# A change to a kernel

A Trainium2 kernel in raw Bass. Each change is traced through the code before it is run; then its result is given, and at the end why.

## The kernel

This version passes the check below. Parts that the changes do not touch are left out, as marked.

~~~python
from contextlib import ExitStack
import concourse.bass as bass
from concourse import mybir
P = 128
ALU = mybir.AluOpType
ACT = mybir.ActivationFunctionType
AX = mybir.AxisListType
F32 = mybir.dt.float32
BF16 = mybir.dt.bfloat16
I32 = mybir.dt.int32
RMAX = bass.bass_isa.ReduceOp.max
class Steps:
    def __init__(self, sem):
        self.sem, self.base, self.n = sem, 0, 0
# ... lines 15 to 19 left out
def metaformer(nc, x, offw, offb, dcnw, wgat, att_s, att_d, b_gat, ln_g, ln_b, w1, b1, w2, b2, edges, out,
               general_always=False):
    B, C, H, W = x.shape
    HW = H * W
    M = B * HW
    NT = M // P
    TB = HW // P
    K = 9
    NOFF = 3 * K
    HEADS, NE = att_s.shape
# ... lines 30 to 35 left out
    NSEG = EC // SEG
    CAP = 56
    PCAP = 16
    PICKED = 104
    OWN = 56
    REST = 96
    SUB = 10
    NSUB = NT // 4
    PC = SUB * NSUB
    ROW = HEADS + HEADS * (NE + 1)
    VAL = HEADS * (NE + 1)
    LO = 64
    assert PC == OWN + REST // 4 and EC % SEG == 0 and NSEG * 2 == NT and M == LO * LO and NE == 4
    with ExitStack() as ctx:
        def sb(name, shape, dt=F32):
            return ctx.enter_context(nc.sbuf_tensor(name, shape, dt))
        def sem(name):
            return ctx.enter_context(nc.semaphore(name))
# ... lines 54 to 57 left out
        lo_rows = nc.dram_tensor("lo_rows", [PC, P], BF16)
# ... lines 59 to 66 left out
        def late(shape):
# ... lines 68 to 71 left out
            assert late_at[0] <= B * PH * PW
# ... lines 73 to 80 left out
        assert CELLS == 2 * YI
# ... lines 82 to 89 left out
        NSC, NST = 6912, 2 * K * C
        scratch = sb("scratch", [P, NSC])
        samp = scratch[:, NSC - NST:].rearrange("p (u k c) -> p u k c", u=2, k=K)
        ident = sb("ident", [P, P])
# ... lines 94 to 105 left out
        PARTS = 2
        CODES = PARTS * P
        GROUPS = NT // PARTS
# ... lines 109 to 111 left out
        edge_ring = scratch[:, 2048:2048 + RING * 2 * SEG].bitcast(I32).rearrange("p (r s e) -> p r s e", r=RING, s=2)
# ... lines 113 to 119 left out
        dve_gate = sb("dve_gate", [P, 64])
# ... lines 121 to 131 left out
        pairs1 = sb("pairs1", [P, NSEG * PCAP])
        pairs2 = sb("pairs2", [P, PICKED + 8])
        lost = sb("lost", [P, 2])
        pk_i = sb("pk_i", [P, 6, PC], I32)
        pk_src = sb("pk_src", [P, PC], I32)
        pk_row = sb("pk_row", [P, PC])
        pk_lo = sb("pk_lo", [P, PC], BF16)
        pk_lo_f = sb("pk_lo_f", [P, OWN])
        lo_digits = sb("lo_digits", [P // 2, P], BF16)
        pk_code = sb("pk_code", [P, PC])
        pk_hi = sb("pk_hi", [P, PC])
        pk_group = sb("pk_group", [P, PC])
        pk_void = sb("pk_void", [P, PC])
        pk_bound = sb("pk_bound", [P, 2, PC])
        pk_out = sb("pk_out", [P, 2, PC])
# ... lines 147 to 169 left out
        val = scratch[:, PAIRS:PAIRS + 2 * SUB * VAL].rearrange("p (u c v) -> p u c v", u=2, v=VAL)
        hi_hot = scratch[:, PAIRS + 2 * SUB * VAL:PAIRS + 2 * SUB * (VAL + NT)].rearrange("p (u c i) -> p u c i", u=2, i=NT)
        assert VAL + NT <= P // 2
        NR = 10
        code_hot = arena[:, AFTER:AFTER + NR * CODES].rearrange("p (r l) -> p r l", r=NR)
        assert SUB % NR == 0
        SPREAD = PAIRS + 2 * SUB * (VAL + NT)
        spread = scratch[:, SPREAD:SPREAD + NR * GROUPS * VAL].rearrange("p (r i v) -> p r i v", r=NR, i=GROUPS)
        GROUP = SPREAD + NR * GROUPS * VAL
        group_hot = scratch[:, GROUP:GROUP + 2 * SUB * GROUPS].rearrange("p (u c i) -> p u c i", u=2, i=GROUPS)
        assert GROUP + 2 * SUB * GROUPS <= 6656
        hid = scratch[:, 0:2048].rearrange("p (f t) -> p f t", f=4)
        wins_flat = scratch[:, PAIRS:PAIRS + NT * NE * NE]
        lost_to = scratch[:, PAIRS + NT * NE * NE:PAIRS + NT * NE * (NE + 2)].rearrange("p (n i e) -> p n i e", n=2, i=NT)
# ... lines 184 to 188 left out
        cmp = scratch[:, 6656:6912].rearrange("p (n i) -> p n i", n=8)
# ... lines 190 to 193 left out
        g_lohi = sb("g_lohi", [P, 2, GC])
        beta_mean = sb("beta_mean", [P, NE])
        act_gate = sb("act_gate", [P, 4])
        off_sb = arena[:, 0:NT * NOFF].rearrange("p (t c) -> p t c", c=NOFF)
        TK = NT * K
        OROWS = 8
        NCH = H // OROWS
        col_sums = scratch[:, NSC - 2 * OROWS * W - NOFF:NSC - NOFF].rearrange("p (u f) -> p u f", u=2)
        add_taps = scratch[:, NSC - NOFF:NSC]
        (py, px, cy, cx, hy0, hy1, hx0, hx1, mask) = (
            arena[:, NT * NOFF + n * TK:NT * NOFF + (n + 1) * TK].rearrange("p (t k) -> p t k", k=K) for n in range(9))
        (cy_i, cx_i, by_i, bx_i) = (
            arena[:, NT * NOFF + (9 + n) * TK:NT * NOFF + (10 + n) * TK].bitcast(I32).rearrange("p (t k) -> p t k", k=K)
            for n in range(4))
        at = AFTER + NR * CODES
        bigf = arena[:, at:at + NT * VAL]
        big = bigf[:, :].rearrange("p (i h f) -> p i h f", h=HEADS, f=NE + 1)
        at += NT * VAL
        rest = scratch[0:32, 4096:4096 + 4 * (PICKED - OWN)]
        rest_top = scratch[0:32, 4096 + 4 * (PICKED - OWN):4096 + 4 * (PICKED - OWN) + REST + 8]
        dst_part = arena[:, at:at + 4 * NT * HEADS].rearrange("p (c h i) -> p c h i", c=4, i=NT)
        turned_keys = [scratch[:, 4096 + n * SEG:4096 + (n + 1) * SEG].bitcast(I32) for n in range(2)]
        POOL_CONST = 8
        UNITS = NE * NSUB
# ... lines 218 to 224 stand in the diff
            bounds = []
            for k, z in ((c0 + BLOCK, 4.5), (c0 + 1, -4.5)):
                rank = k * (1.0 - 1.0 / (9.0 * k) + z / (3.0 * k ** 0.5)) ** 3
                bounds.append(min(max(int((1.0 - rank / 64.0) * GROUPS), 0), GROUPS - 1))
            return bounds[0], bounds[1] + 1
        def step_window(s):
            bounds = [window(c) for c in range(s * SUB, (s + 1) * SUB)]
# ... lines 232 to 237 stand in the diff
        w_in, offw_in = sem("w_in"), sem("offw_in")
        ident_ready, ring_ready, pad_ready, add_ready = (sem(n) for n in ("ident_ready", "ring_ready", "pad_ready",
                                                                          "add_ready"))
        cols_done, cols_copied = sem("cols_done"), sem("cols_copied")
        e_in = [sem(f"e_in{r}") for r in range(RING)]
        pool_step = sem("pool_step")
        x_turned, x_copied = sem("x_turned"), sem("x_copied")
        var_ready, root_done = sem("var_ready"), sem("root_done")
        general_known = sem("general_known")
        g_rows_in = [[sem(f"general_{n}_in{u}") for n in ("src", "dst")] for u in range(2)]
        (g_step, g_free, g_edges_in, g_idx, g_lg, g_ex, g_spread, g_used, g_sums, g_gate) = (
            sem("general_" + n) for n in ("step", "free", "edges_in", "idx", "lg", "ex", "spread", "used", "sums",
                                          "gate"))
        normed, n_turned, n_copied = sem("normed"), sem("n_turned"), sem("n_copied")
        cells_out = [sem(f"cells_out{b}") for b in range(B)]
        off_done, off_read, mask_done = sem("off_done"), sem("off_read"), sem("mask_done")
        dve = sem("dve")
        sampled = sem("sampled")
        cells_in = [sem(f"cells_in{s}") for s in range(6)]
        scaled_a, scaled_v, turned, samp_ready, conv_done, conv_read = (
            sem(n) for n in ("scaled_a", "scaled_v", "turned", "samp_ready", "conv_done", "conv_read"))
        hot_ready, hist_done = sem("hot_ready"), sem("hist_done")
        hist_copied, hist_read = sem("hist_copied"), sem("hist_read")
        t_normed, t_turned, t_copied = sem("t_normed"), sem("t_turned"), sem("t_copied")
        shift_ready, t_normed_a, w_att_ready = sem("shift_ready"), sem("t_normed_a"), sem("w_att_ready")
        proj_done, proj_read, rows_ready, rows_out = (sem(n) for n in ("proj_done", "proj_read", "rows_ready", "rows_out"))
        amax_ready, amax_done, last_done = sem("amax_ready"), sem("amax_done"), sem("last_done")
        pair_idx_ready, pair_used = sem("pair_idx_ready"), sem("pair_used")
# ... lines 266 to 272 stand in the diff
        up_done, hid_ready, down_done, y_ready = sem("up_done"), sem("hid_ready"), sem("down_done"), sem("y_ready")
        sums_done = sem("sums_done")
        gates_ready, outputs_weighed, second_weighed = sem("gates_ready"), sem("outputs_weighed"), sem("second_weighed")
        dn_ready, dn_exp = sem("dn_ready"), sem("dn_exp")
        sc_ready, sc_exp = sem("sc_ready"), sem("sc_exp")
        res_ready, res_turned, res_copied, res_out = (sem(n) for n in ("res_ready", "res_turned", "res_copied", "res_out"))
        block = ctx.enter_context(nc.Block())
        PARAMS = [(offb_sb[:, :], offb.partition_broadcast(P)), (dcnw_sb[:, :, :], dcnw), (wgat_sb[:, 0:HE], wgat),
                  (w1_sb[:, :, :], w1.rearrange("e d f -> d e f")),
                  (w2_sb[:, :, :, :], w2.rearrange("e (f p) d -> p e f d", p=P)),
                  (b1_sb[:, :, :], b1),
                  (b2_sb[:, :, :], b2.partition_broadcast(P))]
        PARAMS += [(small[:, n, :], v.partition_broadcast(P)) for n, v in enumerate(
            (att_s.rearrange("h e -> (h e)"), att_d.rearrange("h e -> (h e)"), b_gat, ln_g, ln_b))]
        @block.sync
        def _(sp):
            for b in range(B):
                sp.dma_start(chan[:, b * HW:(b + 1) * HW], x[b].rearrange("c h w -> c (h w)")).then_inc(x_in[b], 16)
            sp.wait_ge(pad_ready, 1)
            sp.dma_start(offw_sb[:, :, 0:NOFF], offw).then_inc(offw_in, 16)
            for dst, src in PARAMS:
                sp.dma_start(dst, src).then_inc(w_in, 16)
            for b in range(B):
                sp.wait_ge(normed, b + 1)
                n = b * TB
                sp.dma_start(cells[b][:, 0:C].rearrange("(i p) c -> p i c", p=P), n_tok[:, n:n + TB, :]).then_inc(cells_out[b], 16)
                sp.dma_start(cells[b][P - W:HW - W, C:2 * C].rearrange("(i p) c -> p i c", p=P), n_tok[:, n + 1:n + TB, :])\
                    .then_inc(cells_out[b], 16)
                sp.dma_start(cells[b][0:P - W, C:2 * C], n_tok[W:P, n, :]).then_inc(cells_out[b], 16)
            def segment(it):
                if it >= RING:
                    sp.wait_ge(hot_ready, it - RING + 1)
                for s in range(2):
                    sp.dma_start(edge_ring[:, it % RING, s, :],
                                 edges[s].rearrange("(p e) -> p e", p=P)[:, it * SEG:(it + 1) * SEG]).then_inc(e_in[it % RING], 16)
            def rows(b):
                sp.wait_ge(rows_ready, b + 1)
                i = slice(b * TB, (b + 1) * TB)
                r = slice(b * HW, (b + 1) * HW)
                sp.dma_start(src_rows[r, :].rearrange("(i p) c -> p i c", p=P), trow[:, i, :]).then_inc(rows_out, 16)
                sp.dma_start(dst_rows[r, :].rearrange("(i p) c -> p i c", p=P), a_dst[:, i, :]).then_inc(rows_out, 16)
# ... lines 314 to 316 left out
                segment(it)
            rows(2)
            sp.wait_ge(picked, 1)
            for q in range(4):
                n = PICKED - OWN
                sp.dma_start(rest[:, q * n:(q + 1) * n], pairs2[32 * q:32 * q + 32, OWN:PICKED]).then_inc(rest_in, 16)
            def digits_in(p):
                sp.dma_start(lo_all[:, p % 2, :],
                             lo_rows[p * SUB:(p + 1) * SUB].rearrange("c p -> (c p)").partition_broadcast(P))\
                    .then_inc(lo_in[p % 2], 16)
            early = OWN // SUB
            sp.wait_ge(digits_copied, 1)
            sp.dma_start(lo_rows[0:early * SUB], lo_digits[0:early * SUB, :]).then_inc(lo_out, 16)
            sp.wait_ge(lo_out, 16)
# ... lines 331 to 344 stand in the diff
                digits_in(p)
            sp.wait_ge(general_known, 1)
            general = sp.value_load(general_i[0:1, 0:1], min_val=0, max_val=1)
            with sp.If(general == 1):
                with sp.Fori(0, EC // GC) as it:
                    sp.wait_ge(g_free, it + 1)
                    for s in range(2):
                        sp.dma_start(g_edge[:, s, :], edges[s].rearrange("(p e) -> p e", p=P)[:, bass.ds(it * GC, GC)])\
                            .then_inc(g_edges_in, 16)
            for g in range(NT // 4):
                sp.wait_ge(res_copied, g + 1)
                b, h = divmod(g, TB // 4)
                sp.dma_start(out[b].rearrange("c h w -> c (h w)")[:, h * 512:(h + 1) * 512],
                             chan[:, g * 512:(g + 1) * 512]).then_inc(res_out, 16)
            sp.wait_ge(res_out, 16 * (NT // 4))
        @block.gpsimd
        def _(pool):
            st = Steps(pool_step)
            st.add(nc.gpsimd.memset(ident[:, :], 0.0))
            pool.wait_ge(pool_step, st.now())
            nc.gpsimd.affine_select(out=ident[:, :], in_=ident[:, :], compare_op=ALU.not_equal, fill=1.0,
# ... lines 366 to 373 left out
            st.add(nc.gpsimd.iota(part_i[:, 0:1], [[0, 1]], base=0, channel_multiplier=1))
            st.add(nc.gpsimd.iota(by_i, [[0, B], [P // W, TB], [1, 3], [0, 3]], base=-1, channel_multiplier=0))
            st.add(nc.gpsimd.iota(bx_i, [[0, NT], [0, 3], [1, 3]], base=-1, channel_multiplier=0))
            st.add(nc.gpsimd.iota(lanes[:, :, :], [[4, LO // 4], [1, 4]], base=0, channel_multiplier=0,
                                  allow_small_or_imprecise_dtypes=True))
            assert st.n == POOL_CONST, st.n
            for c in range(0, PC, BLOCK):
                lo, hi = window(c)
                nc.gpsimd.memset(pk_bound[:, 0, c:c + BLOCK], float(lo))
                ins = nc.gpsimd.memset(pk_bound[:, 1, c:c + BLOCK], float(hi - 1))
            ins.then_inc(bounds_ready, 1)
            for t in range(NT):
                u = t % 2
                if t % TB == 0:
# ... lines 388 to 395 stand in the diff
                            bass.IndirectOffsetOnAxis(ap=idx_i[:, t, k:k + 1], axis=0))\
                            .then_inc(cells_in[3 * u + g], 16)
            pool.wait_ge(amax_ready, 1)
            nc.gpsimd.partition_all_reduce(amax[:, :], amax_p[:, :], P, RMAX).then_inc(amax_done, 1)
            pool.wait_ge(rows_out, 32 * B)
            for p in range(NSUB):
                u = p % GOT
                if p == 0:
                    pool.wait_ge(pair_idx_ready, 1)
                if p * SUB < OWN <= (p + 1) * SUB - 1:
                    pool.wait_ge(pair_idx_ready, 2)
                if p >= GOT:
                    pool.wait_ge(pair_used, p - GOT + 1)
                for c in range(SUB):
                    j = p * SUB + c
                    if j >= LEAD:
                        pool.wait_ge(spread_used, NR + j - LEAD + 1)
# ... lines 413 to 415 left out
            pool.wait_ge(lost_ready, 1)
            nc.gpsimd.partition_all_reduce(lost_all[:, :], lost[:, 0:1], P, RMAX).then_inc(lost_done, 1)
            pool.wait_ge(general_known, 1)
            general = pool.value_load(general_i[0:1, 0:1], min_val=0, max_val=1)
            with pool.If(general == 1):
                nc.gpsimd.memset(pool_gate[:, 0:2], 0.0).then_inc(g_gate, 1)
                with pool.Fori(0, EC // GC // 2) as it:
                    for u in range(2):
                        pool.wait_ge(g_idx, 2 * it + u + 1)
                        pool.wait_ge(g_gate, 2 * it + u + 1)
                        nc.gpsimd.tensor_tensor(pool_gate[:, 0:1], ident[:, 0:1], ident[:, 1:2], ALU.add).then_inc(g_gate, 1)
# ... lines 427 to 439 left out
        def _(pe):
            pe.wait_ge(ident_ready, 1)
            for b in range(B):
                pe.wait_ge(x_in[b], 16)
                for h in range(2):
# ... lines 445 to 447 left out
                    for q in range(4):
                        t = 4 * g + q
                        mm = nc.tensor.transpose(banks[6 + g % 2][:, q * P:(q + 1) * P], chan[:, t * P:(t + 1) * P], ident[:, :])
# ... lines 451 to 462 left out
            for b in range(B):
                pe.wait_ge(normed, b + 1)
                for h in range(2):
# ... lines 466 to 468 left out
                    for q in range(4):
                        mm = nc.tensor.transpose(banks[2 + g % 2][:, q * P:(q + 1) * P], n_tok[:, 4 * g + q, :], ident[:, :])
# ... lines 471 to 487 left out
            def turn(m):
# ... lines 489 to 491 left out
                for j in range(3):
                    for c in range(4):
                        mm = nc.tensor.matmul(banks[m % 2][:, j * P:(j + 1) * P], cell[:, t % 2, 3 * g + j, c, :], ident[:, :],
                                              is_transpose=True, start=(c == 0), stop=(c == 3))
                mm.then_inc(turned, 1)
            def weigh(m):
                t, g = divmod(m, 3)
                pe.wait_ge(samp_ready, m + 1)
                if g == 0 and t >= 2:
                    pe.wait_ge(conv_read, t - 1)
                for k in range(3 * g, 3 * g + 3):
                    mm = nc.tensor.matmul(banks[2 + t % 2][:, 0:C], samp[:, t % 2, k, :], dcnw_sb[:, k, :],
                                          start=(k == 0), stop=(k == K - 1))
                if g == 2:
                    mm.then_inc(conv_done, 1)
# ... lines 507 to 523 left out
            def turn_tokens(b, h, bank):
                for q in range(4):
                    mm = nc.tensor.transpose(banks[bank][:, q * P:(q + 1) * P], t_norm[b][:, 4 * h + q, :], ident[:, :])
# ... lines 527 to 534 left out
            def up(n, f):
                s, e = divmod(n, NE)
                pe.wait_ge(t_copied, s + 1)
                if n >= 1:
                    pe.wait_ge(hid_ready, NF * (n - 1) + f + 1)
                nc.tensor.matmul(banks[4 + f][:, :], w1_sb[:, e, f * P:(f + 1) * P], chan[:, s * 512:(s + 1) * 512],
                                 start=True, stop=True).then_inc(up_done, 1)
            def down(n):
                e = n % NE
                pe.wait_ge(hid_ready, NF * n + NF)
                if n >= 1:
                    pe.wait_ge(y_ready, n)
                for q in range(4):
                    for f in range(NF):
                        mm = nc.tensor.matmul(banks[6][:, q * C:(q + 1) * C],
                                              hid[:, (n % 2) * NF + f, q * P:(q + 1) * P], w2_sb[:, e, f, :],
                                              start=(f == 0), stop=(f == NF - 1))
                mm.then_inc(down_done, 1)
            pe.wait_ge(w_att_ready, 1)
            for m in range(3 * NT):
                turn(m)
                if m > 0:
                    weigh(m - 1)
                if m % 6 in HIST_SLOTS:
                    count_edges(m // 6, *HIST_SLOTS[m % 6])
# ... lines 560 to 565 stand in the diff
                if b >= 0 and m % 24 == 7:
                    pe.wait_ge(t_normed, b + 1)
                    pe.wait_ge(hist_read, 4 * (b + 1) + 1)
                    turn_tokens(b, 0, 7)
                if b >= 0 and m % 24 == 8:
                    pe.wait_ge(t_copied, 2 * b + 1)
                    turn_tokens(b, 1, 7)
# ... lines 573 to 582 stand in the diff
            nc.tensor.transpose(banks[2][0:early, 0:P], pk_lo_f[:, 0:early], ident[:, :]).then_inc(digits_turned, 1)
            up(n0 + 1, 0)
            up(n0 + 1, 1)
            pe.wait_ge(t_normed, B)
# ... lines 587 to 592 stand in the diff
            sum_part = [banks[0][:, 0:half], banks[1][:, 0:half]]
# ... lines 594 to 600 stand in the diff
            hv = hist_sb[:, :].rearrange("l (i h) -> l h i", h=2)
            for h in range(2):
                nc.tensor.matmul(banks[7][:, ROW:ROW + NT], fold[:, h, :], hv[:, h, :], start=(h == 0), stop=(h == 1))
            pe.wait_ge(rows_ready, B)
            nc.tensor.matmul(banks[7][:, 0:ROW], last_row[:, :], trow[:, NT - 1, :], start=True, stop=True)\
                .then_inc(last_done, 1)
            def dst_logits(p):
                pe.wait_ge(lo_ready, p + 1)
# ... lines 609 to 615 stand in the diff
                    for c in range(c0, c1):
                        at = (c - c0) * P
                        mm = nc.tensor.matmul(banks[(2, 3, 7)[g]][:, at:at + n], lo_turned[:, p % 2, c, :],
                                              a_dst_heads[:, :, i0:i0 + n // HEADS], start=True, stop=True)
                    mm.then_inc(dst_done, 1)
            def add_pairs(s, u, e, last=False):
                for col in QUARTER[e]:
                    pe.wait_ge(spread_ready, SUB * s + col + 1)
                    r = (s * SUB + col) % NR
                    lo, hi = window(s * SUB + col)
                    for q in range(PARTS):
# ... lines 627 to 647 stand in the diff
            general = pe.value_load(general_i[0:1, 0:1], min_val=0, max_val=1)
            with pe.If(general == 1):
                for h in range(2):
                    mm = nc.tensor.matmul(sum_part[h], zero_f[:, 0:P], zero_f[:, 0:half], start=True, stop=False)
                mm.then_inc(g_used, NR)
                with pe.Fori(0, EC // GC) as it:
                    for col in range(GC):
                        pe.wait_ge(g_spread, GC * it + col + 1)
                        for q in range(PARTS):
                            mm = nc.tensor.matmul(sum_part[q], code_hot[:, col % NR, q * P:(q + 1) * P],
                                                  spread[:, col % NR, :, :], start=False, stop=False)
                        mm.then_inc(g_used, 1)
                for h in range(2):
                    mm = nc.tensor.matmul(sum_part[h], zero_f[:, 0:P], zero_f[:, 0:half], start=False, stop=True)
                mm.then_inc(g_sums, 1)
            for g in range(NT // 4):
# ... lines 664 to 668 left out
                for q in range(4):
                    t = 4 * g + q
                    parts = [x_tok[:, t, :], y_of(t)[:, 0, :], y_of(t)[:, 1, :]]
                    for n, part in enumerate(parts):
                        mm = nc.tensor.matmul(banks[4 + g % 2][:, q * P:(q + 1) * P], part, ident[:, :],
# ... lines 674 to 676 left out
        def _(ac):
# ... lines 678 to 738 left out
            def evict(m):
                t, g = divmod(m, 3)
                ac.wait_ge(turned, m + 1)
# ... lines 742 to 765 left out
            n0 = 20
            hidden(n0, 1)
            ac.wait_ge(digits_turned, 1)
            early = OWN // SUB * SUB
# ... lines 770 to 778 left out
            def pair_exp(s):
                ac.wait_ge(pair_lg, s + 1)
                nc.scalar.activation(ex[:, :, :], lg[:, 3, :, :], ACT.Exp).then_inc(pair_ex, 1)
            for n in range(n0 + 1, PAIR_UNIT):
# ... lines 783 to 785 left out
            for p in range(NSUB):
                if PAIR_UNIT + p < UNITS:
                    hidden(PAIR_UNIT + p, 0)
                    hidden(PAIR_UNIT + p, 1)
                if p < NSUB - 1:
# ... lines 791 to 800 left out
            nc.scalar.sqrt(warm[:, 0:1], ident[:, 0:1])
            root(cmp[:, 1, :], 2 * B + 1)
            nc.scalar.activation(warm[:, 1:2], ident[:, 0:1], ACT.Exp)
# ... lines 804 to 820 left out
        def _(ve):
            st = Steps(dve)
            V = nc.vector
            def done(ins):
                st.add(ins)
                ve.wait_ge(dve, st.now())
# ... lines 827 to 844 left out
            V.memset(lost[:, :], 0.0)
            V.memset(fold[:, :, :], 0.0)
            done(V.memset(dve_gate[:, :], 0.0))
            ve.wait_ge(ident_ready, 1)
            for h in range(2):
                V.tensor_tensor(fold[:, h, h * LO:(h + 1) * LO], ident[:, 0:LO], ident[:, LO:P], ALU.add)
            done(V.tensor_tensor(add_taps, ident[:, 0:NOFF], ident[:, 32:32 + NOFF], ALU.add))
            V.tensor_tensor(add_taps, add_taps, ident[:, 64:64 + NOFF], ALU.add).then_inc(add_ready, 1)
# ... lines 853 to 871 left out
            def sampling(b):
# ... lines 873 to 913 left out
                V.tensor_copy(act_gate[:, 2:3], ident[:, 0:1]).then_inc(sampled, 1)
# ... lines 915 to 921 left out
            V.tensor_copy(act_gate[:, 3:4], ident[:, 0:1]).then_inc(w_att_ready, 1)
# ... lines 923 to 929 left out
            def residual(t):
                ve.wait_ge(conv_done, t + 1)
                V.tensor_tensor(x_tok[:, t, :], banks[2 + t % 2][:, 0:C], x_tok[:, t, :], ALU.add).then_inc(conv_read, 1)
                ve.wait_ge(conv_read, t + 1)
                done(V.bn_stats(stats[:, t, :], x_tok[:, t, :]))
# ... lines 935 to 938 left out
            def token_scale(b):
                i = slice(b * TB, (b + 1) * TB)
                s = stats[:, i, :]
                a, d, v = (st_a[:, j, i] for j in range(3))
                V.tensor_tensor(a, s[:, :, 1], s[:, :, 4], ALU.add)
                V.tensor_tensor(d, s[:, :, 1], s[:, :, 4], ALU.subtract)
                done(V.tensor_tensor(v, s[:, :, 2], s[:, :, 5], ALU.add))
                V.tensor_scalar(mean[:, i], a, 0.5, None, ALU.mult)
                done(V.tensor_tensor(d, d, d, ALU.mult))
                done(V.scalar_tensor_tensor(out=v, in0=d, scalar=C / 4.0, in1=v, op0=ALU.mult, op1=ALU.add))
                V.tensor_scalar(rstd[:, i], v, 1.0 / C, EPS_T, ALU.mult, ALU.add).then_inc(var_ready, 1)
# ... lines 950 to 956 left out
            def outputs(n):
                s, e = divmod(n, NE)
                ve.wait_ge(down_done, n + 1)
                V.tensor_tensor(y_img[s // 2][:, (s % 2) * 4:(s % 2) * 4 + 4, e, :],
                                banks[6][:, :].rearrange("p (q c) -> p q c", q=4),
                                b2_sb[:, e, :].unsqueeze(1).to_broadcast([P, 4, C]), ALU.add).then_inc(y_ready, 1)
# ... lines 963 to 969 left out
            def token_rows(b, bank):
# ... lines 971 to 978 left out
                V.tensor_copy(act_gate[:, 1:2], ident[:, 0:1]).then_inc(rows_ready, 1)
                V.tensor_copy(act_gate[:, 3:4], ident[:, 0:1]).then_inc(proj_read, 1)
# ... lines 981 to 994 left out
            def unpack_kept(it):
# ... lines 996 to 998 left out
                V.tensor_tensor(lost[:, 0:1], lost[:, 0:1], kept[:, CAP:CAP + 1], ALU.max)
                V.scalar_tensor_tensor(out=lost[:, 1:2], in0=kept[:, PCAP:PCAP + 1], scalar=float(M) + 0.5,
                                       in1=lost[:, 1:2], op0=ALU.is_gt, op1=ALU.max)
                V.tensor_copy(pairs1[:, it * PCAP:(it + 1) * PCAP], kept[:, 0:PCAP])
# ... lines 1003 to 1009 left out
            def pick_pairs(tops, left, r0, n, last):
                for r in range(r0 // 8, (r0 + n) // 8):
                    top = tops[:, 8 * r:8 * r + 8]
                    done(V.max(top, left))
                    done(V.match_replace(left, top, left, 0.0))
                if last:
                    done(V.max(tops[:, r0 + n:r0 + n + 8], left))
            def turn_keys():
                key, row = turned_keys
                done(V.tensor_scalar(key, pairs1[:, :], -1.0, None, ALU.add))
                V.tensor_scalar(row, key, 12, None, ALU.arith_shift_right)
                done(V.tensor_scalar(key, key, M - 1, None, ALU.bitwise_and))
                done(V.scalar_tensor_tensor(out=pairs1[:, :], in0=key, scalar=float(M), in1=row, op0=ALU.mult, op1=ALU.add))
                done(V.scalar_tensor_tensor(out=pairs1[:, :], in0=row, scalar=0.5, in1=pairs1[:, :],
                                            op0=ALU.is_gt, op1=ALU.mult))
            def unpack(c0, c1):
                c = slice(c0, c1)
                V.tensor_scalar(pk_void[:, c], pairs2[:, c], 0.5, 64.0, ALU.is_lt, ALU.mult)
                done(V.tensor_copy(pk_i[:, 0, c], pairs2[:, c]))
                V.tensor_scalar(pk_i[:, 1, c], pk_i[:, 0, c], M - 1, None, ALU.bitwise_and)
                done(V.tensor_scalar(pk_i[:, 2, c], pk_i[:, 0, c], 12, None, ALU.arith_shift_right))
                V.tensor_scalar(pk_i[:, 3, c], pk_i[:, 2, c], P - 1, None, ALU.bitwise_and)
                V.tensor_scalar(pk_i[:, 4, c], pk_i[:, 2, c], CODES - 1, None, ALU.bitwise_and)
                V.tensor_scalar(pk_i[:, 5, c], pk_i[:, 2, c], 8, None, ALU.arith_shift_right)
                V.tensor_scalar(pk_src[:, c], pk_i[:, 1, c], -1.0, float(M - 1), ALU.mult, ALU.add)
                done(V.tensor_scalar(pk_i[:, 0, c], pk_i[:, 2, c], 7, None, ALU.arith_shift_right))
                if c0 == 0:
                    V.tensor_copy(pk_lo_f[:, c], pk_i[:, 3, c])
                done(V.tensor_copy(pk_lo[:, c], pk_i[:, 3, c]))
                V.tensor_copy(act_gate[:, 2:3], ident[:, 0:1]).then_inc(pair_idx_ready, 1)
                V.tensor_copy(pk_code[:, c], pk_i[:, 4, c])
                V.tensor_tensor(pk_group[:, c], pk_i[:, 5, c], pk_void[:, c], ALU.add)
                V.tensor_tensor(pk_hi[:, c], pk_i[:, 0, c], pk_void[:, c], ALU.add)
                ve.wait_ge(bounds_ready, 1)
                V.tensor_tensor(pk_out[:, 0, c], pk_i[:, 5, c], pk_bound[:, 0, c], ALU.is_lt)
                done(V.tensor_tensor(pk_out[:, 1, c], pk_i[:, 5, c], pk_bound[:, 1, c], ALU.is_gt))
                done(V.tensor_tensor(pk_out[:, 0, c], pk_out[:, 0, c], pk_out[:, 1, c], ALU.max))
                done(V.scalar_tensor_tensor(out=pk_out[:, 0, c], in0=pk_void[:, c], scalar=0.5, in1=pk_out[:, 0, c],
                                            op0=ALU.is_lt, op1=ALU.mult))
                done(V.tensor_reduce(lost_out[:, 0:1], pk_out[:, 0, c], AX.X, ALU.max))
                done(V.tensor_tensor(lost[:, 0:1], lost[:, 0:1], lost_out[:, 0:1], ALU.max))
# ... lines 1051 to 1064 left out
            def spread_column(u, col, code, lo=0, hi=GROUPS):
# ... lines 1066 to 1070 left out
            def hots(s, u):
                c = slice(s * SUB, (s + 1) * SUB)
                lo, hi = step_window(s)
                i0, i1 = NT // GROUPS * lo, NT // GROUPS * hi
                if s >= 2:
                    ve.wait_ge(spread_ready, SUB * (s - 1))
                one_hots(hi_hot[:, u, :, i0:i1], pk_hi[:, c], SUB, i0, i1)
                st.add(one_hots(group_hot[:, u, :, lo:hi], pk_group[:, c], SUB, lo, hi))
                ve.wait_ge(dve, st.now())
            def dst_sums(s, u):
                lo, hi = step_window(s)
                i0, i1 = NT // GROUPS * lo, NT // GROUPS * hi
                w = i1 - i0
                for g, (c0, c1) in enumerate(DGROUPS):
                    ve.wait_ge(dst_done, len(DGROUPS) * s + g + 1)
                    n = c1 - c0
                    got = banks[(2, 3, 7)[g]][:, 0:n * P].rearrange("p (c f) -> p c f", c=n)[:, :, 0:HEADS * w]
# ... lines 1088 to 1093 stand in the diff
            def turned_digits(s):
                ve.wait_ge(lo_in[s % 2], 16 * (s // 2 + 1))
                V.tensor_scalar(lo_turned[:, s % 2, :, :].rearrange("p c n -> p (c n)"), lo_all[:, s % 2, :], part_f[:, 0:1],
                                None, ALU.is_equal).then_inc(lo_ready, 1)
            def weighted(s, u):
                ve.wait_ge(pair_ex, s + 1)
                done(messages(u, src_got[:, s % GOT, :, :], SUB))
                V.tensor_copy(act_gate[:, 1:2], ident[:, 0:1]).then_inc(pair_used, 1)
            def spreads(s, u, e):
                for col in QUARTER[e]:
                    ve.wait_ge(spread_used, SUB * s + col + 1)
                    n = s * SUB + col
                    spread_column(u, col, pk_code[:, n:n + 1], *window(n)).then_inc(spread_ready, 1)
            def own_logits():
# ... lines 1108 to 1137 left out
            for m in range(3 * NT):
# ... lines 1139 to 1151 left out
                if j == 2:
                    if it > 0:
                        residual(2 * it - 1)
                    hot(1)
                if b >= 0 and m % 24 == 2:
                    token_scale(b)
                if j == 5:
                    residual(2 * it)
# ... lines 1160 to 1162 left out
                    token_rows(b, 7)
                if it + 1 < NSEG:
                    if j == 3:
                        edge_keys(it + 1)
                        keep(0)
                        keep(1)
                    if j == 4:
                        keep(2)
                        keep(3)
                        keep(4)
                    if j == 5:
                        keep(5)
                        keep(6)
                else:
# ... lines 1177 to 1231 stand in the diff
            for p in range(NSUB):
# ... lines 1233 to 1253 stand in the diff
                    own_rows()
            outputs(UNITS - 1)
            ve.wait_ge(lost_done, 1)
            V.tensor_scalar(general_i[:, :], lost_all[:, :], 0.5, None, ALU.is_gt).then_inc(general_known, 1)
            ve.wait_ge(sums_done, 1)
            ve.wait_ge(general_known, 1)
            general = ve.value_load(general_i[0:1, 0:1], min_val=0, max_val=1)
            with ve.If(general == 1):
                V.tensor_copy(big, rows4)
                V.tensor_copy(act_gate[:, 1:2], ident[:, 0:1]).then_inc(g_free, 1)
                V.tensor_copy(act_gate[:, 2:3], ident[:, 0:1]).then_inc(g_step, 1)
                G_STEPS = 5
                with ve.Fori(0, EC // GC // 2) as it:
                    for u in range(2):
# ... lines 1268 to 1279 left out
                        V.tensor_scalar(dve_gate[0:1, 0:1], iota_f[0:1, 0:1], 0.0, None, ALU.add).then_inc(g_free, 1)
                        ve.wait_ge(g_used, GC * (2 * it + u) + NR)
                        one_hots(group_hot[:, 0, 0:GC, :], g_lohi[:, 1, :], GC, 0, GROUPS)
# ... lines 1283 to 1291 left out
                        assert gs.n == G_STEPS, gs.n
# ... lines 1293 to 1347 left out
            V.tensor_copy(act_gate[:, 2:3], ident[:, 0:1]).then_inc(gates_ready, 1)
# ... lines 1349 to 1379 left out
~~~

## The check

Each version is built for the chip and then run in the instruction-level simulator with its race detector on. The run must end, and the outputs must be finite and agree with the reference within bounds. A version can fail by a data race, a semaphore race, a deadlock, NaN or inf, wrong values, a read of memory that it has not written, or a refusal by the build. The simulator fills memory that was never written with NaN and refuses most reads of bytes that still belong to an earlier tile. The race detector takes semaphore waits and drains, with what follows from them, as order. Queue order serves between TensorE's matmuls and transposes, except in the row-tile case below; on another engine it does not order a compute instruction's write after an earlier compute instruction's read, whatever the distance. It also counts as data races, when nothing orders them, two engines on one PSUM bank and 32-partition quadrant, reads included; two matmuls from different row tiles of one tiling mode into one bank and quadrant; and two Pool instructions in which different Q7 cores both read or both write the same 16 partitions, the cores being counted from each operand's start partition. A wait on an engine's compute instruction covers its earlier compute instructions. Most reads of SBUF or PSUM bytes last written under another tensor's name are refused, padding included.

## Change 1, to the kernel above

~~~diff
--- before.py
+++ after.py
@@ -218,7 +218,7 @@
         PAIR_UNIT = 24
         FIRST_UP = 33
         HIST_SLOTS = {3: (0, 14), 4: (14, CAP // 2)}
-        LEAD = 17
+        LEAD = 25
         BLOCK = 5
         def window(c):
             c0 = c // BLOCK * BLOCK
@@ -232,6 +232,7 @@
             return min(b[0] for b in bounds), max(b[1] for b in bounds)
         CORNERS = 12
         BY_ACT = 7
+        AHEAD = 4
         QUARTER = [range(0, 2), range(2, 5), range(5, 7), range(7, SUB)]
         banks = [ctx.enter_context(nc.psum_tensor(f"bank{n}", [P, 512], F32)) for n in range(8)]
         x_in = [sem(f"x_in{b}") for b in range(B)]
@@ -266,7 +267,8 @@
         picked, rest_in, rest_picked, rest_out = (sem(n) for n in ("picked", "rest_in", "rest_picked", "rest_out"))
         lost_ready, lost_done = sem("lost_ready"), sem("lost_done")
         pair_in = [sem(f"pair_in{u}") for u in range(GOT)]
-        pair_lg, pair_ex, last_read, bounds_ready = sem("pair_lg"), sem("pair_ex"), sem("last_read"), sem("bounds_ready")
+        pair_lg, pair_ex, last_read, bounds_ready, dst_read = (sem(n) for n in (
+            "pair_lg", "pair_ex", "last_read", "bounds_ready", "dst_read"))
         digits_turned, digits_copied = sem("digits_turned"), sem("digits_copied")
         lo_out, lo_in, lo_ready, dst_done = sem("lo_out"), [sem(f"lo_in{u}") for u in range(2)], sem("lo_ready"), sem("dst_done")
         spread_ready, spread_used = sem("spread_ready"), sem("spread_used")
@@ -331,14 +333,18 @@
             digits_in(0)
             rows(3)
             digits_in(1)
+            sp.wait_ge(lo_ready, 1)
+            digits_in(2)
             sp.wait_ge(rest_picked, 1)
             for q in range(4):
                 n = REST // 4
                 sp.dma_start(pairs2[32 * q:32 * q + 32, OWN:PC], rest_top[:, q * n:(q + 1) * n]).then_inc(rest_out, 16)
+            sp.wait_ge(lo_ready, 2)
+            digits_in(3)
             sp.wait_ge(pair_idx_ready, 2)
             sp.dma_start(lo_rows[early * SUB:PC].rearrange("c p -> p c"), pk_lo[:, early * SUB:PC],
                          allow_slow_non_contiguous=True).then_inc(lo_out, 16)
-            for p in range(2, NSUB):
+            for p in range(4, NSUB):
                 if p == early:
                     sp.wait_ge(lo_out, 32)
                 sp.wait_ge(lo_ready, p - 1)
@@ -388,8 +394,8 @@
                     pool.wait_ge(cells_out[t // TB], 48)
                     pool.wait_ge(sampled, t // TB + 1)
                 for g in range(3):
-                    if t >= 2:
-                        pool.wait_ge(turned, 3 * (t - 2) + g + 1)
+                    if 3 * t + g >= AHEAD:
+                        pool.wait_ge(turned, 3 * t + g - AHEAD + 1)
                     for k in range(3 * g, 3 * g + 3):
                         nc.gpsimd.indirect_dma_start(
                             cell[:, u, k, :, :].rearrange("p c f -> p (c f)"), None, squares[t // TB],
@@ -560,6 +566,8 @@
                 n, f = divmod(m - FIRST_UP, 3)
                 if n >= 0 and f < NF:
                     up(n, f)
+                if m == 3 * NT - 1:
+                    weigh(m)
                 if n >= 1 and f == NF:
                     down(n - 1)
                 b = m // 24 - 1
@@ -573,10 +581,8 @@
                 if b >= 0 and m % 24 == 18:
                     pe.wait_ge(hist_read, 4 * (b + 1) + 3)
                     project(b, 7)
-            weigh(3 * NT - 1)
             n0 = (3 * NT - FIRST_UP) // 3 - 1
             assert (3 * NT - FIRST_UP) % 3 == 0 and n0 == 20
-            down(n0)
             pe.wait_ge(pair_idx_ready, 1)
             pe.wait_ge(conv_read, NT - 1)
             early = OWN // SUB * SUB
@@ -587,6 +593,7 @@
             turn_tokens(B - 1, 0, 0)
             pe.wait_ge(t_normed_a, 1)
             turn_tokens(B - 1, 1, 1)
+            down(n0)
             pe.wait_ge(conv_read, NT)
             project(B - 1, 3)
             half = NT // 2 * VAL
@@ -594,7 +601,6 @@
             for h in range(2):
                 mm = nc.tensor.matmul(sum_part[h], zero_f[:, 0:P], zero_f[:, 0:half], start=True, stop=False)
             mm.then_inc(spread_used, NR)
-            down(n0 + 1)
             up(n0 + 2, 0)
             up(n0 + 2, 1)
             pe.wait_ge(hist_copied, 1)
@@ -609,7 +615,7 @@
                 if p == 0:
                     pe.wait_ge(last_read, 1)
                 else:
-                    pe.wait_ge(pair_lg, p)
+                    pe.wait_ge(dst_read, p)
                 lo, hi = step_window(p)
                 i0, n = NT // GROUPS * lo, NT // GROUPS * (hi - lo) * HEADS
                 for g, (c0, c1) in enumerate(DGROUPS):
@@ -627,21 +633,22 @@
                         mm = nc.tensor.matmul(sum_part[q][:, lo * VAL:hi * VAL], code_hot[:, r, q * P:(q + 1) * P],
                                               spread[:, r, 0:hi - lo, :], start=False, stop=(last and col == SUB - 1))
                     mm.then_inc(sums_done if last and col == SUB - 1 else spread_used, 1)
-            down(n0 + 2)
+            down(n0 + 1)
+            dst_logits(0)
             up(n0 + 3, 0)
             up(n0 + 3, 1)
-            dst_logits(0)
+            down(n0 + 2)
+            dst_logits(1)
             down(n0 + 3)
             assert n0 + 4 == PAIR_UNIT
             for p in range(NSUB):
                 n = PAIR_UNIT + p
-                if p < NSUB - 1:
-                    dst_logits(p + 1)
-                if n < UNITS:
-                    up(n, 0)
-                    up(n, 1)
+                up(n, 0)
+                up(n, 1)
                 for e in range(NE):
-                    if e == 3 and n < UNITS:
+                    if e == 2 and p < NSUB - 2:
+                        dst_logits(p + 2)
+                    if e == 3:
                         down(n)
                     add_pairs(p, p % 2, e, last=(p == NSUB - 1))
             pe.wait_ge(general_known, 1)
@@ -1088,6 +1095,7 @@
                     done(V.tensor_tensor(dst_part[:, 0:n, :, 0:w], got.rearrange("p c (h i) -> p c h i", i=w),
                                          hi_hot[:, u, c0:c1, i0:i1].unsqueeze(2).to_broadcast([P, n, HEADS, w]), ALU.mult))
                     done(V.tensor_reduce(dst_got[:, u, c0:c1, :], dst_part[:, 0:n, :, 0:w], AX.X, ALU.add))
+                V.tensor_copy(act_gate[:, 1:2], ident[:, 0:1]).then_inc(dst_read, 1)
             def logits(s, u):
                 ve.wait_ge(pair_in[s % GOT], 16 * SUB * (s // GOT + 1))
                 exponents(done, src_got[:, s % GOT, :, :], dst_got[:, u, :, :], SUB).then_inc(pair_lg, 1)
@@ -1177,55 +1185,53 @@
                     if j == 2:
                         turn_keys()
                     if j == 3:
-                        pick_pairs(pairs2, pairs1[:, :], 0, 32, False)
+                        pick_pairs(pairs2, pairs1[:, :], 0, 24, False)
                     if j == 4:
-                        pick_pairs(pairs2, pairs1[:, :], 32, 32, False)
-                    if j == 5:
-                        pick_pairs(pairs2, pairs1[:, :], 64, PICKED - 64, True)
+                        pick_pairs(pairs2, pairs1[:, :], 24, 16, False)
                 n, late_out = divmod(m - FIRST_UP - 8, 3)
                 if n >= 0 and late_out == 0:
                     outputs(n)
+                if m == 3 * NT - 1:
+                    pick_pairs(pairs2, pairs1[:, :], 40, 16, False)
             n0 = 20
-            V.tensor_scalar(lost[:, 0:1], lost[:, 0:1], lost[:, 1:2], None, ALU.max)
-            done(V.tensor_copy(dve_gate[:, 1:2], ident[:, 0:1]))
-            V.tensor_tensor(lost[:, 0:1], lost[:, 0:1], pairs2[:, PICKED:PICKED + 1], ALU.max).then_inc(picked, 1)
             unpack(0, OWN)
+            residual(NT - 1)
+            token_scale(B - 1)
+            hots(0, 0)
             add_counts(NSEG - 1)
             ve.wait_ge(hist_read, NSEG)
             V.tensor_copy(hist_sb[0:LO, :], hist_acc[0:LO, 0:LO])
             V.tensor_copy(hist_sb[LO:P, :], hist_acc[LO:P, LO:2 * LO]).then_inc(hist_copied, 1)
-            outputs(n0 - 1)
-            residual(NT - 1)
-            token_scale(B - 1)
-            hots(0, 0)
             token_inverse(B - 1)
             i = slice((B - 1) * TB, NT)
             V.scalar_tensor_tensor(out=shift[:, i], in0=mean[:, i], scalar=-1.0, in1=rstd[:, i],
                                    op0=ALU.mult, op1=ALU.mult).then_inc(shift_ready, 1)
             token_norm(B - 1, 4)
+            outputs(n0 - 1)
+            pick_pairs(pairs2, pairs1[:, :], OWN, PICKED - OWN, True)
+            V.tensor_scalar(lost[:, 0:1], lost[:, 0:1], lost[:, 1:2], None, ALU.max)
+            done(V.tensor_copy(dve_gate[:, 1:2], ident[:, 0:1]))
+            V.tensor_tensor(lost[:, 0:1], lost[:, 0:1], pairs2[:, PICKED:PICKED + 1], ALU.max).then_inc(picked, 1)
             outputs(n0)
-            ve.wait_ge(rest_in, 64)
-            pick_pairs(rest_top, rest, 0, 40, False)
             token_rows(B - 1, 3)
             V.tensor_reduce(amax_p[:, :], trow[:, :, 0:HEADS].rearrange("p i h -> p h i"), AX.X, ALU.max)\
                 .then_inc(amax_ready, 1)
             V.tensor_copy(a_dst_heads[:, :, :], a_dst[:, :, :].rearrange("p i h -> p h i"))
             turned_digits(0)
-            pick_pairs(rest_top, rest, 40, 16, False)
-            outputs(n0 + 1)
+            ve.wait_ge(rest_in, 64)
+            pick_pairs(rest_top, rest, 0, 24, False)
             ve.wait_ge(last_done, 1)
             V.tensor_copy(count[:, :], banks[7][:, ROW:ROW + NT])
             V.tensor_copy(last_tok[:, :], banks[7][:, 0:ROW]).then_inc(last_read, 1)
-            pick_pairs(rest_top, rest, 56, 40, True)
+            outputs(n0 + 1)
+            turned_digits(1)
+            pick_pairs(rest_top, rest, 24, 24, False)
+            dst_sums(0, 0)
+            outputs(n0 + 2)
+            hots(1, 1)
+            pick_pairs(rest_top, rest, 48, 48, True)
             done(V.tensor_tensor(lost[0:32, 0:1], lost[0:32, 0:1], rest_top[:, REST:REST + 1], ALU.max))
             V.tensor_copy(act_gate[:, 1:2], ident[:, 0:1]).then_inc(rest_picked, 1)
-            outputs(n0 + 2)
-            turned_digits(1)
-            dst_sums(0, 0)
-            ve.wait_ge(rest_out, 64)
-            unpack(OWN, PC)
-            V.tensor_scalar(lost[:, 0:1], lost[:, 0:1], 1.0 if general_always else 0.0, None, ALU.add)\
-                .then_inc(lost_ready, 1)
             ve.wait_ge(amax_done, 1)
             logits(0, 0)
             weighted(0, 0)
@@ -1233,21 +1239,24 @@
                 u = p % 2
                 spreads(p, u, 0)
                 if p < NSUB - 1:
-                    hots(p + 1, 1 - u)
+                    if p > 0:
+                        hots(p + 1, 1 - u)
                     dst_sums(p + 1, 1 - u)
+                if p < NSUB - 2:
+                    turned_digits(p + 2)
                 spreads(p, u, 1)
                 if p < NSUB - 1:
                     logits(p + 1, 1 - u)
-                if 0 < p and PAIR_UNIT + p <= UNITS:
-                    outputs(PAIR_UNIT + p - 1)
+                outputs(PAIR_UNIT + p - 1)
                 spreads(p, u, 2)
                 if p < NSUB - 1:
                     weighted(p + 1, 1 - u)
-                if p < NSUB - 2:
-                    turned_digits(p + 2)
+                if p == 0:
+                    ve.wait_ge(rest_out, 64)
+                    unpack(OWN, PC)
+                    V.tensor_scalar(lost[:, 0:1], lost[:, 0:1], 1.0 if general_always else 0.0, None, ALU.add)\
+                        .then_inc(lost_ready, 1)
                 spreads(p, u, 3)
-                if p == 0:
-                    outputs(n0 + 3)
                 if p == 1:
                     own_logits()
                 if p == 6:
~~~

### Trace

1. Hunks in order.
 - `LEAD` 17→25: paces the pool gathers on `spread_used`.
 - `AHEAD = 4`, later the `turned` wait for `cell`.
 - New semaphore `dst_read`.
 - SP: `digits_in(2)` and `digits_in(3)` move up around the `rest_out` DMAs; the loop starts at 4.
 - PE: `weigh(95)` enters the m loop; `down(n0)`, `down(n0+1)`, `dst_logits` move, the latter two steps ahead; banks 2, 3, 7.
 - DVE: `dst_sums` increments `dst_read`; picks regrouped as 24, 16, 16, then 48 late; `rest` picks 24, 24, 48; the wait on `rest_out` with `unpack(OWN, PC)` moves into trip p=0 behind `spreads(0, 0, 2)`.

2. Constants. `M == LO * LO` = 4096, so NT = 32 and NSUB = 8. PC = 56 + 24 = 80, UNITS = 32, GROUPS = 16, NR = 10. `PAIR_UNIT + p` runs from 24 to 31, so dropping the `n < UNITS` tests changes nothing.

3. Gathers. Does `AHEAD` reuse a `cell` slot too soon? Unit m = 3t+g reuses the bytes of unit m-6 and needs `turned` at m-5. The wait asks for m-3, which is stricter. Trip m=4 waits for 1, m=95 for 92. `turn(m-4)` does not depend on unit m, so no cycle arises. `LEAD` at j=79 asks for 10+55 = 65, and PE reaches that.

4. Digits. `digits_in(2)` overwrites `lo_all` slot 0 after `lo_ready` 1, where `turned_digits(0)` has read it; `digits_in(3)` waits for 2; p=4 waits for 3. `turned_digits(p + 2)` overwrites a `lo_turned` slot last read by `dst_logits(p)`; `dst_sums(p + 1)` before it has waited for `dst_done` of step p+1, a later PE instruction. Closed.

5. Banks 2, 3, 7. `dst_logits(p)` waits `pe.wait_ge(dst_read, p)`, incremented after the `done(...)` reductions of `dst_sums(p - 1)`. Step 0 waits for `last_read`, after bank 7 and the bank 3 projection have been read by DVE. No conflict shows.

6. PE against DVE.
 - `down(20)` needs `y_ready` 20, from `outputs(19)`, issued without needing `down(20)`.
 - `down(22)` needs `outputs(21)`, which precedes `dst_sums(0)`.
 - `dst_logits(1)` needs `dst_sums(0)` and `lo_ready` 2, both earlier on DVE.
 - `down(23)` needs `outputs(22)`, and `outputs(23)` stands in trip 0, before `down(24)` needs it.
 - `dst_logits(2)` at e=2 needs `dst_sums(1)` and `turned_digits(2)`, both before `spreads(0, 0, 1)`.
 - At m=95 `weigh(95)` needs only the eviction of `turned` 96; DVE reaches `outputs(18)` independently.
 No cycle is visible; the ACT order is partly left out.

7. Picks. Units 0..24, 24..40, 40..56 finish before `unpack(0, OWN)`; the last pick starts at 56 and writes up to column 112 = `PICKED + 8`. `picked` follows it. The SP copies of `pairs2` into `rest` are awaited by `rest_in` 64 before `rest` is altered. `hots(0, 0)` writes `group_hot`, over the `samp` bytes, only after `residual(31)` waited for conv_done 32. Closed.

8. The moved wait: what did `ve.wait_ge(rest_out, 64)` protect? SP reads `rest_top[:, q * n:(q + 1) * n]` with n = 24, issued after `rest_picked`. `rest_top` is `scratch[0:32, 4288:4392]`: 4096 + 4·48 = 4288, length 104. The q=3 copy reads columns 4360..4384. Before the change the wait preceded every spread; it now follows three quarters of step 0.

9. Where does `spread` lie? It starts at PAIRS + 2·10·(VAL+32), each ring column spanning 16·VAL. The definition of PAIRS is left out, as is the number of heads. The head count is bounded by `dst_logits`, which puts up to 32·HEADS columns into a 128-column pitch: HEADS at most 4, and the pitch fits 4. `hid` holds 0:2048 while `val` is live, so PAIRS is at least 2048; with VAL = 20 the assert `GROUP + 2 * SUB * GROUPS <= 6656` holds it to at most 2096. Taking 2048: SPREAD = 2048 + 1040 = 3088, pitch 320. Column 3 begins at 4048, column 4 at 4368.

10. Width written: `window(0)` has k=5, z=4.5: 5·(1 − 0.022 + 0.671)³ ≈ 22.4, lower bound int(0.65·16) = 10; the upper end clips to 16. Six groups, 120 columns. Column 3 writes 4048..4168, over `rest`, which only DVE used by then, with `done` after each pick. Column 4 writes 4368..4488 on all partitions, hence 4368..4384 on partitions 0..31: bytes that the q=3 copy reads.

11. Does any other line order that copy's read before column 4? Column 4 is in `QUARTER[1]`, `range(2, 5)`, so `spreads(0, 0, 1)` writes it. DVE waits between `rest_picked` and there are `amax_done`, `pair_in[0]`, `pair_ex`, `spread_used`, `dst_done`, and `lo_in[0]` 32 in `turned_digits(2)`. `digits_in(2)` is issued by SP ahead of the `rest_out` copies, so its completion says nothing of them. `digits_in(3)` is consumed by `turned_digits(3)` in trip 1. Pool waits `pair_idx_ready` 2 only at p=5. None carries `rest_out`. The Trainium skill's DMA page gives the completion semaphore as the ordering available to a kernel author, and DVE takes it only after `spreads(0, 0, 2)`.

12. Effect elsewhere: `unpack(OWN, PC)` itself still follows `rest_out`, and its `pk_*` columns from 56 are read from step 5 on, so its placement is otherwise sound.

13. Weighing. No build refusal, hang or unwritten read shows. The overlap of `spread` column 4 with the DMA source `rest_top` has no order at all, so the detector should meet it on any schedule, before any output is compared. It rests on the unseen values of PAIRS and HEADS, which the asserts nearly pin. Forecast: a data race in SBUF between the SP copy out of `rest_top` and the DVE spread write.

Verdict before the run: it fails with a data race (chance of passing: 17 in 100).

### Result

The version failed with a data race.

~~~text
RaceCondition: Single-core race (core 0)
WRITE(scratch) without proper synchronization with prior op READ(scratch) that updates rest_out to 64, but this WRITE only waited on rest_out >= 0. The prior op is SDMA packets on HWDGE queue of SP (qSPDynamicHW) engines 0,1,2,3,4,5,6,7,8,9,10,11,12,13,14,15 (#80 on engine 0).
Prior Instruction I-158 :  SP DMACopy out=[dt.float32@pairs2_set+10808:[[112, 32], [1, 24]]] in=[dt.float32@scratch_set+4360:[[6912, 32], [1, 24]]] queue=qSPDynamicHW mode=Copy oob_is_err=True cce_op=AluOpType.bypass single_packet=False ant_dge_precooked=False  update:S[rest_out]+=16
Current Instruction I-8531 : DVE TensorTensor out=[dt.float32@scratch_set+4368:[[6912, 128], [1, 120]]] in=[dt.float32@scratch_set+6362:[[6912, 128], [1, 6], [0, 20]], dt.float32@scratch_set+2128:[[6912, 128], [0, 6], [1, 20]]] op=AluOpType.mult  update:S[spread_ready]++1
~~~

## Trying a fix

Steps 10 and 11 found it: the read at `scratch_set+4360` is the q=3 copy, and the DVE write at 4368, 120 wide, is `spread` column 4. The `rest_out` wait has to precede `spreads(p, u, 1)` in trip 0; `unpack(OWN, PC)` may stay late.

~~~diff
--- before.py
+++ after.py
@@ -1245,4 +1245,6 @@
                 if p < NSUB - 2:
                     turned_digits(p + 2)
+                if p == 0:
+                    ve.wait_ge(rest_out, 64)
                 spreads(p, u, 1)
                 if p < NSUB - 1:
@@ -1253,5 +1255,4 @@
                     weighted(p + 1, 1 - u)
                 if p == 0:
-                    ve.wait_ge(rest_out, 64)
                     unpack(OWN, PC)
                     V.tensor_scalar(lost[:, 0:1], lost[:, 0:1], 1.0 if general_always else 0.0, None, ALU.add)\
~~~

All four copies have then read `rest_top` before column 4 is written; columns 0 and 1 end below 4288, and the message's 2128 and 6362 confirm the layout. The copies need only `rest_picked` and earlier `lo_ready` counts, so the earlier wait closes no cycle. `unpack` still follows it on DVE. What remains is a second fault hidden by this stop, perhaps in left-out ACT lines; a pass is likelier than not. Chance of passing: 82 in 100.

The patched version passed the check.

The pass confirms the moved wait and, in the simulator, the ACT order behind it; the patched version was not run on a chip. It cures the fault and gives up running `spreads(0, 0, 1)` and `spreads(0, 0, 2)` ahead of the copies. "has to precede `spreads(p, u, 1)`" is too strict: only column 4 needs it. "need only `rest_picked`" is false: SP also passes `sp.wait_ge(picked, 1)`, `sp.wait_ge(digits_copied, 1)`, `sp.wait_ge(lo_out, 16)` and `rows(3)` first. The line that raises `digits_copied` is left out, but `turned_digits(2)`, ahead of the moved wait, already waits for `digits_in(2)`, which SP issues behind that wait, so the printed code shows that the move closes no cycle through it.

## Why change 1 failed

The rule is that a compute instruction may overwrite a DMA's source only after its read is known to be done. It comes from the message and from the Trainium skill's DMA page, where the completion semaphore is the order a kernel author has. Before the change, `ve.wait_ge(rest_out, 64)` stood ahead of every `spreads` call and protected the overlay.

A chip is exposed too: a late copy would carry spread products into `pairs2` as keys. No run on a chip shows how often.

The trace in hindsight. The forecast was right, and steps 8 to 11 decided it: the wait's old duty, the two address ranges, and the search for any other line carrying `rest_out`. These steps hold. Step 9 inferred PAIRS from the extent of `hid` and an assert, and HEADS from the column pitch in `dst_logits`, because the definition of PAIRS and the shape behind `HEADS, NE = att_s.shape` are not shown; the addresses in the message confirm PAIRS = 2048 and VAL = 20. Step 6 left the ACT order open. The patched version only moves the wait on `rest_out` earlier within trip 0, so its pass in the simulator settles that doubt there. No second fault showed.

To carry over. When a wait on a DMA's completion moves later, list every write it used to precede and compare addresses with that DMA's source, since views of one scratch tensor can overlay each other under different names.
